# A change to a kernel

A Trainium2 kernel in raw Bass. Each change is traced through the code before it is run; then its result is given, and at the end why.

## The inputs

The reference program's inputs, by name, type and shape:

~~~text
x: float32 [16, 64, 256]
ctx_768: float32 [16, 1024, 192]
L0_xattn_Wq: float32 [256, 256]
L0_xattn_bq: float32 [256]
L0_xattn_Wk: float32 [256, 192]
L0_xattn_bk: float32 [256]
L0_xattn_Wv: float32 [256, 192]
L0_xattn_bv: float32 [256]
L0_attn_w_qkv: float32 [256, 768]
L0_attn_ln_w: float32 [256]
L0_attn_w_proj: float32 [256, 256]
L0_ffn_gate_w: float32 [8, 256]
L0_ffn_w1: float32 [8, 256, 704]
L0_ffn_w2: float32 [8, 704, 256]
L0_ffn_w3: float32 [8, 256, 704]
L0_ffn_sw1: float32 [256, 384]
L0_ffn_sw2: float32 [384, 256]
L0_ffn_sw3: float32 [256, 384]
L1_xattn_Wq: float32 [256, 256]
L1_xattn_bq: float32 [256]
L1_xattn_Wkv: float32 [512, 192]
L1_xattn_bkv: float32 [512]
L1_xattn_Wo: float32 [256, 256]
L1_xattn_bo: float32 [256]
L1_attn_attention_mask: int32 [4, 512]
L1_attn_ln_attn_g: float32 [256]
L1_attn_ln_attn_b: float32 [256]
L1_attn_Wq: float32 [256, 256]
L1_attn_bq: float32 [256]
L1_attn_Wk: float32 [256, 256]
L1_attn_bk: float32 [256]
L1_attn_Wv: float32 [256, 256]
L1_attn_bv: float32 [256]
L1_attn_ln_conv_g: float32 [256]
L1_attn_ln_conv_b: float32 [256]
L1_attn_conv_w: float32 [256, 64, 4]
L1_attn_conv_b: float32 [256]
L1_attn_ln_boom_g: float32 [256]
L1_attn_ln_boom_b: float32 [256]
L1_attn_Wb: float32 [1024, 256]
L1_attn_bb: float32 [1024]
L1_attn_Wu: float32 [256, 1024]
L1_attn_bu: float32 [256]
L1_ffn_router_W: float32 [256, 8]
L1_ffn_router_b: float32 [8]
L1_ffn_W1: float32 [8, 256, 1024]
L1_ffn_b1: float32 [8, 1024]
L1_ffn_W2: float32 [8, 1024, 256]
L1_ffn_b2: float32 [8, 256]
L2_xattn_Wq: float32 [256, 512]
L2_xattn_Wk: float32 [192, 512]
L2_xattn_Wv: float32 [192, 512]
L2_xattn_Wo: float32 [512, 256]
L2_xattn_bo: float32 [256]
L2_attn_theta_log: float32 [128]
L2_attn_nu_log: float32 [128]
L2_attn_gamma_log: float32 [128]
L2_attn_B_re: float32 [128, 256]
L2_attn_B_im: float32 [128, 256]
L2_attn_C_re: float32 [256, 128]
L2_attn_C_im: float32 [256, 128]
L2_attn_D: float32 [256]
L2_ffn_Wg: float32 [256, 8]
L2_ffn_bg: float32 [8]
L2_ffn_W1: float32 [8, 256, 1024]
L2_ffn_W2: float32 [8, 256, 1024]
L2_ffn_W3: float32 [8, 1024, 256]
L3_xattn_Wq: float32 [256, 512]
L3_xattn_Wk: float32 [192, 512]
L3_xattn_Wv: float32 [192, 512]
L3_xattn_Wo: float32 [512, 256]
L3_xattn_bo: float32 [256]
L3_attn_in_proj_w: float32 [256, 1024]
L3_attn_conv_w: float32 [512, 1, 3]
L3_attn_conv_b: float32 [512]
L3_attn_x_proj_w: float32 [512, 544]
L3_attn_dt_proj_w: float32 [512, 512]
L3_attn_dt_proj_b: float32 [512]
L3_attn_out_proj_w: float32 [512, 256]
L3_attn_A_log: float32 [512, 16]
L3_attn_D_param: float32 [512]
L3_ffn_k0: bool [512, 1024]
L3_ffn_k1: bool [1024, 1024]
L3_ffn_k2: bool [1024, 256]
L3_ffn_s0: float32 []
L3_ffn_s1: float32 []
L3_ffn_s2: float32 []
~~~

## The kernel

This version passes the check below. Parts that the changes do not touch are left out, as marked.

~~~python
import concourse.bass as bass
from concourse import mybir
from contextlib import ExitStack
F32 = mybir.dt.float32
F32R = mybir.dt.float32r
U8 = mybir.dt.uint8
I32 = mybir.dt.int32
ALU = mybir.AluOpType
ACT = mybir.ActivationFunctionType
AX = mybir.AxisListType
P = 128
B, S, D = 16, 64, 256
T = B * S
NT = T // P
DC = D // P
SK, CC = 1024, 192
C1 = CC - P
KT = SK // P
HALF = 512
HT = NT // 2
# ... lines 21 to 23 left out
class Chip:
    SEMS = 36
    def __init__(self, nc):
# ... lines 27 to 51 left out
        self.first_keys_in, self.first_context_in = nc.alloc_semaphore("first_keys_in"), nc.alloc_semaphore("first_context_in")
        self.first_keys = self.first_contexts = 0
# ... lines 54 to 62 left out
    def wait_far(self, eng):
        if self.far_loads:
            eng.wait_ge(self.far, 16 * self.far_loads)
class Stage:
    def __init__(self, chip):
        self.chip, self.nc = chip, chip.nc
        self.mine = list(chip.sets[chip.stages % 2])
        self.other = chip.sets[(chip.stages + 1) % 2]
        self.first = chip.stages == 0
        chip.stages += 1
        self.stack = ExitStack()
# ... lines 74 to 78 left out
    def sbuf(self, *shape, dtype=F32):
        self.chip.names = n = self.chip.names + 1
        return self.stack.enter_context(self.nc.sbuf_tensor(f"buf{n}", list(shape), dtype))
    def psum(self, *shape):
        self.chip.names = n = self.chip.names + 1
        return self.stack.enter_context(self.nc.psum_tensor(f"acc{n}", list(shape), F32))
    def sems(self, n):
        return [self.mine.pop() for _ in range(n)]
# ... lines 87 to 95 left out
class Chain:
    def __init__(self, eng, sem, base=0):
        self.eng, self.sem, self.base, self.n = eng, sem, base, 0
# ... lines 99 to 102 left out
class Statistics:
    def __init__(self, chip, st, src, twice=False, ahead=False):
        self.src, self.twice, self.n, self.ahead = src, twice, chip.norm, ahead
        self.measured, self.rooted = st.sems(2)
        self.raw = st.sbuf(P, NT, 6)
    def tile(self, dve, j):
        n = self.n
        if self.ahead and j == NT - 1:
            return
        dve.bn_stats(self.raw[:, j, :], self.src[:, j, :]).then_inc(self.measured, 1)
        dve.wait_ge(self.measured, 2 * j + 1)
        dve.bn_aggr(n.mv[:, j, :], self.raw[:, j, :]).then_inc(self.measured, 1)
# ... lines 115 to 142 left out
class Ahead:
    def __init__(self, chip, st, statistics, keep, tiles):
        self.chip, self.statistics, self.keep, self.tiles = chip, statistics, keep, tiles
        self.links = 0
        self.rooted, self.inverted, self.normed, self.turned = st.sems(4)
        chip.normed_tiles = tiles
    def normalise(self, pool, tiles):
        n, s, at = self.chip.norm, self.statistics, slice(tiles.start, tiles.stop)
# ... lines 151 to 174 left out
    def turn(self, pe, acc):
# ... lines 176 to 180 left out
    def copy(self, act, acc, dst, gain=None):
        act.wait_ge(self.turned, 1)
        for c in range(DC):
            if gain is None:
                act.copy(dst[:, c, halves(0)], acc(c))
            else:
                act.activation(dst[:, c, halves(0)], acc(c), ACT.Identity, bias=gain[:, 1, c:c + 1], scale=gain[:, 0, c:c + 1])
class FirstHalf:
    def __init__(self, chip, st, statistics, keep, dst, banks):
        self.chip, self.statistics, self.keep, self.dst, self.banks = chip, statistics, keep, dst, banks
        self.scaled, self.by_act, self.by_dve, self.turned = st.sems(4)
        chip.normed_tiles = HT
    def scale(self, dve, x):
        n, at = self.chip.norm, slice(2 * x, 2 * x + 2)
# ... lines 195 to 199 left out
    def on_vector(self, dve, measure, meanwhile=None):
        n, src = self.chip.norm, self.statistics.src
# ... lines 202 to 212 left out
    def on_scalar(self, act, meanwhile=None):
        n, src = self.chip.norm, self.statistics.src
# ... lines 215 to 238 left out
class LateRows:
    def __init__(self, chip, landed):
        self.chip, self.landed = chip, landed
    def one_tile(self, dve, c, X, j):
        chip, n = self.chip, self.chip.norm
# ... lines 244 to 271 left out
class StepWeights:
    def __init__(self, chip, sb, w):
        C = 4
        self.x_part, self.dt = sb(P, C, HALF), sb(P, C, HALF)
        self.loads = [(self.x_part[:, :, :], w["L3_attn_x_proj_wT"]), (self.dt[:, :, :], w["L3_attn_dt_proj_w"])]
        self.filled, self.copied, self.kept = chip.step_filled, chip.step_copied, chip.step_kept
    def products(self, pe, banks, units):
        C = 4
# ... lines 280 to 292 left out
class FirstKeys:
    UNITS = 6
    def __init__(self, chip, sb, w):
        self.ct0, self.ct1 = sb(P, SK), sb(P, SK)
        self.Wk0, self.Wv0, self.Wkv1, self.bk = sb(P, D), sb(P, D), sb(P, D), sb(P, DC)
        self.kT, self.v = sb(P, DC, SK), sb(P, KT, D)
        q = "L1_xattn_"
        self.loads = [(self.ct0[:, :], w["ctxT"][0, 0:P])] + [(self.ct1[g * C1:g * C1 + C1, :], w["ctxT"][0, P:CC]) for g in range(2)] + [
            (self.Wk0[:, :], w[q + "Wk"][0:P]), (self.Wkv1[0:C1, :], w[q + "Wk"][P:CC]),
            (self.Wv0[:, :], w[q + "Wv"][0:P]), (self.Wkv1[C1:P, :], w[q + "Wv"][P:CC]), (self.bk[:, :], w[q + "bk"])]
        self.filled, self.ready = chip.first_kv_filled, chip.first_kv_ready
# ... lines 304 to 334 left out
class Norm:
    def __init__(self, sb):
        self.mv, self.eps, self.raw = sb(P, NT, 2), sb(P, 1), sb(P, 6)
        self.spread, self.minus_half = sb(P, NT), sb(P, NT)
        self.var, self.std, self.rstd, self.shift, self.rstd2, self.shift2 = (sb(P, NT) for _ in range(6))
def idle_products(chip, pe, acc, n):
    for _ in range(n):
        pe.matmul(acc[:, 0:D], chip.ident[:, :], chip.zeros[:, :], start=True, stop=True)
BY_SCALAR = (1, 4, 6)
BY_VECTOR = (0, 2, 3, 5, 7)
LATE_BY_SCALAR = (4, 5, 7)
LATE_BY_VECTOR = (6,)
class Features:
    def __init__(self, first, both, dve_copied, act_copied):
        self.first, self.both, self.dve_copied, self.act_copied = first, both, dve_copied, act_copied
    def wait(self, eng, h):
        if not self.first:
            eng.wait_ge(self.dve_copied, h + 1)
            eng.wait_ge(self.act_copied, h + 1)
        elif h and self.both:
            eng.wait_ge(self.dve_copied, 1)
            eng.wait_ge(self.act_copied, 1)
        elif h:
# ... lines 358 to 364 stand in the diff
    late, chip.late = chip.late, None
    rstd, shift = (n.rstd2, n.shift2) if twice else (n.rstd, n.shift)
    by_scalar, by_vector = BY_SCALAR, BY_VECTOR
    if late:
        by_scalar, by_vector, both, nbanks = LATE_BY_SCALAR, LATE_BY_VECTOR, True, nbanks + DC
# ... lines 370 to 375 stand in the diff
         steps, act_steps, last_measured, last_rooted) = st.sems(14)
        done = {"act": act_done, "dve": dve_done, "steps": steps, "act_steps": act_steps}
        early, then, at = early or {}, then or {}, at or {}
        statistics = Statistics(chip, st, stats, ahead=ahead is not None) if stats is not None else None
        next_norm = Ahead(chip, st, statistics, ahead, NT - 1) if ahead is not None else None
        features = Features(first, both, dve_copied, act_copied)
        def turn_tiles(pe, tiles):
            for j in tiles:
                if j in by_scalar:
                    pe.wait_ge(act_normed, by_scalar.index(j) + 1)
                elif j in by_vector:
# ... lines 387 to 390 left out
        def turn_rest(pe):
            if first:
                turn_tiles(pe, range(HT, NT))
                if sets:
# ... lines 395 to 406 stand in the diff
        def source(c, h):
            acc = turned[c][h][:, :]
            return acc.rearrange("p (b s) -> p b s", s=S) if callable(dst) else acc
        def copy_by_act(act, c, h):
            if gain is None:
                return act.copy(to(c, h), source(c, h))
            return act.activation(to(c, h), source(c, h), ACT.Identity, bias=gain[:, 1, c:c + 1], scale=gain[:, 0, c:c + 1])
        @block.sync
        def _(sync):
            st.clear_other_set(sync)
            chip.load_far(sync, loads)
            if also is not None:
# ... lines 419 to 421 left out
        def prepare(dve):
# ... lines 423 to 425 left out
            dve.sem_inc(prepared, 1)
        @block.vector
        def _(dve):
# ... lines 429 to 432 left out
            elif first:
                dve.bn_stats(n.raw[:, :], src[:, NT - 1, :]).then_inc(last_measured, 1)
# ... lines 435 to 437 left out
                dve.reciprocal(rstd[:, first:NT], n.std[:, first:NT]).then_inc(last_measured, 1)
                dve.wait_ge(last_measured, 3)
            for j in by_vector:
                dve.tensor_scalar(keep[:, j, :], src[:, j, :], n.mv[:, j, 0:1], rstd[:, j:j + 1],
                                  ALU.subtract, ALU.mult).then_inc(dve_normed, 1)
# ... lines 443 to 449 left out
            for h in range(0 if first else 2):
                dve.wait_ge(features_turned, 4 * h + 4)
                if gain is None:
# ... lines 453 to 456 left out
                if each_half is not None:
                    each_half(dve, h, turned, dve_copied, act_copied)
            if setup is not None and not late:
                prepare(dve)
            for i, (half, pairs, (r, w), on, write) in enumerate(jobs):
                if i in at.get("dve", {}):
# ... lines 463 to 469 stand in the diff
                work["dve"](dve)
            if statistics:
                statistics.close(dve)
        @block.scalar
        def _(act):
            def normalise(j):
                act.activation(keep[:, j, :], src[:, j, :], ACT.Identity, bias=shift[:, j:j + 1], scale=rstd[:, j:j + 1]
# ... lines 477 to 479 left out
            else:
                if first:
                    act.wait_ge(last_measured, 2)
                    act.activation(n.std[:, first:NT], n.mv[:, first:NT, 1], ACT.Sqrt, bias=n.eps[:, 0:1]).then_inc(last_rooted, 1)
# ... lines 484 to 489 left out
            for h in range(0 if first else 2):
# ... lines 491 to 494 left out
            if first and not jobs or late:
                last_half()
            for i, (half, pairs, (r, w), on, write) in enumerate(jobs):
                if first and not late and i == rest_at:
                    last_half()
                if i in at.get("act", {}):
# ... lines 501 to 507 stand in the diff
                next_norm.wait_normed(act)
            elif statistics:
                statistics.root(act)
        @block.tensor
        def _(pe):
            if not first:
                idle_products(chip, pe, banks[nbanks - 1], 1)
# ... lines 515 to 517 left out
            if setup is not None:
                pe.wait_ge(prepared, 1)
            halves_in = 0
            for i, (half, pairs, (r, w), on, write) in enumerate(jobs):
                if i == rest_at:
                    turn_rest(pe)
                if needs and i in needs:
                    if i == min(needs):
                        chip.wait_far(pe)
                    pe.wait_ge(done[jobs[needs[i]][3]], turn[needs[i]])
# ... lines 528 to 538 stand in the diff
                work["pe"](pe)
            if statistics:
                idle_products(chip, pe, work["idle"], 4)
        if "pool" in work or next_norm:
            @block.gpsimd
# ... lines 544 to 548 left out
def matmul_jobs(chip, jobs, loads, setup=None, nbanks=6, then=None, stats=None, twice=False, ahead=(), also=None, first=None,
                between=None):
    nc = chip.nc
    with Stage(chip) as st:
        banks = [st.psum(P, HALF) for _ in range(nbanks)]
        loaded, prepared, filled, act_done, dve_done, steps, act_steps, pool_steps = st.sems(8)
        done = {"act": act_done, "dve": dve_done, "steps": steps, "act_steps": act_steps, "pool_steps": pool_steps}
        then = then or {}
        turn, counts = [], {"act": 0, "dve": 0}
        for _, _, on, _ in jobs:
# ... lines 559 to 561 left out
        spare = st.psum(P, HALF)
        block = st.block()
        @block.sync
        def _(sync):
            st.clear_other_set(sync)
            for dst, src in loads[0::2]:
                sync.dma_start(dst, src).then_inc(loaded, 16)
# ... lines 569 to 573 left out
        def _(pe):
# ... lines 575 to 578 left out
            for n, (pairs, (r, w), on, write) in enumerate(jobs):
                if n >= nbanks:
                    before = jobs[n - nbanks][2]
                    pe.wait_ge(done[before], turn[n - nbanks])
# ... lines 583 to 589 left out
        def _(act):
            for dst, src in loads[1::2]:
                act.dma_start(dst, src).then_inc(loaded, 16)
# ... lines 593 to 630 left out
def rows(r):
    return r if isinstance(r, slice) else slice(0, r)
def copy_out(dst):
    def write(eng, acc):
        return eng.copy(dst, acc) if is_scalar_engine(eng) else eng.tensor_copy(dst, acc)
    return write
def is_scalar_engine(eng):
    return eng.engine == mybir.EngineType.Activation
def halves(h):
    return slice(h * HALF, (h + 1) * HALF)
# ... lines 641 to 643 left out
class Phases:
    def __init__(self, chip, sb, w):
        self.chip = chip
# ... lines 647 to 655 left out
        chip, par = self.chip, self.par
# ... lines 657 to 660 left out
        act.activation(self.size, self.rate, ACT.Exp, scale=-1.0).then_inc(chip.lam_ready, 1)
# ... lines 662 to 681 left out
    def table(self, pool):
# ... lines 683 to 687 left out
        for n in range(6):
            k = 1 << n
            a, b, u, v = cos[:, k:k + 1], sin[:, k:k + 1], cos[:, 1:k + 1], sin[:, 1:k + 1]
            t0, t1, new = self.scratch[:, 0, 0:k], self.scratch[:, 1, 0:k], slice(k + 1, 2 * k + 1)
# ... lines 692 to 701 left out
def lru(chip, X, xn, xnT, ident, w, front, ahead):
# ... lines 703 to 705 left out
    with ExitStack() as es:
        sb = buffers(chip, es)
# ... lines 708 to 814 left out
        normed_jobs(chip, X, xn, xnT, ident, [],
                    then={"act": decays}, stats=X, own=recurrence)
def front_views(chip, *shapes):
    views, at = [], 0
# ... lines 819 to 830 left out
def buffers(chip, es):
    def sb(*shape, dtype=F32):
        chip.names = n = chip.names + 1
        return es.enter_context(chip.nc.sbuf_tensor(f"buf{n}", list(shape), dtype))
    return sb
def tile(j):
    return slice(j * P, (j + 1) * P)
# ... lines 838 to 845 left out
        sb = buffers(chip, es)
# ... lines 847 to 974 left out
def conv_pool_mlp(chip, X, xn, xnT, ident, w, front, ahead):
    K, F = 4, 1024
# ... lines 977 to 979 left out
    with ExitStack() as es:
        sb = buffers(chip, es)
        H = sb(P, NT, D)
# ... lines 983 to 1115 left out
        normed_jobs(chip, H, xn, aT, ident, [], gain=gains[:, 1], stats=H, ahead=xn, own=pooled,
                    then={"act": lambda act, done: work["act"](act)})
        g = sb(P, FC, T)
        jobs = []
        for h in range(2):
            for m in range(FC):
                def write(eng, acc, m=m, h=h):
                    return eng.activation(g[:, m, halves(h)], acc, ACT.Gelu, bias=bb[:, m:m + 1])
# ... lines 1124 to 1127 left out
        normed_jobs(chip, H, xn, aT, ident, jobs, gain=gains[:, 2], rest_at=2, own=add_bias)
        jobs = []
        for j in range(NT):
            def write(eng, acc, j=j):
                if j == 0:
                    eng.wait_ge(chip.last_bias_added, 1)
                eng.tensor_tensor(X[:, j, :], X[:, j, :], H[:, j, :], ALU.add).then_inc(chip.folded, 1)
                eng.wait_ge(chip.folded, j + 1)
                return eng.tensor_tensor(X[:, j, :], X[:, j, :], acc, ALU.add)
            jobs.append(([(g[:, k, tile(j)], Wu[:, k, :]) for k in range(FC)], (P, D), "dve", write))
        matmul_jobs(chip, jobs, [], stats=X, ahead=ahead)
E = 8
def peeled(eng, n, first=1, last=0):
# ... lines 1141 to 1148 left out
    jobs = []
    for j in range(NT):
        def write(eng, acc, j=j):
            if gate_bias is None:
                return eng.tensor_copy(logits[:, j, :], acc)
            return eng.tensor_tensor(logits[:, j, :], acc, gate_bias, ALU.add)
        jobs.append((j // 4, [(xnT[:, k, tile(j)], gate[:, k, :]) for k in range(DC)], (P, E), "dve", write))
    normed_jobs(chip, X, xn, xnT, ident, jobs, loads=loads, both=True, then={"dve": lambda dve, done: chip.wait_far(dve)})
class Choice:
    def __init__(self, sb, logits, K):
        self.logits, self.K = logits, K
        self.by_expert, self.all_by_expert, self.upto = sb(P, K, E, NT), sb(P, E, NT), sb(P, E, NT)
        self.picks = self.by_expert[:, :, :, :].rearrange("p k e j -> p k j e")
        self.both = self.all_by_expert[:, :, :].rearrange("p e j -> p j e")
        self.hit, self.rest, self.ex, self.place = (sb(P, NT, E) for _ in range(4))
        self.part, self.top, self.best = sb(P, K, NT, E), sb(P, NT), sb(P, NT)
# ... lines 1165 to 1198 left out
    def rows(self, c, dve, row):
        wide = [P, self.K, NT, E]
        c.link(dve.tensor_tensor(self.part[:, :, :, :], self.picks[:, :, :, :],
                                 self.place[:, :, :].unsqueeze(1).broadcast_to(wide), ALU.mult))
        c.link(dve.tensor_reduce(row[:, :, :].rearrange("p k j -> p (k j)"),
                                 self.part[:, :, :, :].rearrange("p k j e -> p (k j) e"), AX.X, ALU.add))
    def shift(self, dve):
        return dve.tensor_tensor(self.rest[:, :, :], self.logits[:, :, :],
                                 self.top[:, :].unsqueeze(2).broadcast_to([P, NT, E]), ALU.subtract)
    def exponent(self, act):
        return act.activation(self.ex[:, :, :], self.rest[:, :, :], ACT.Exp)
    def weigh(self, c, dve, scale, over_all):
        K = self.K
# ... lines 1212 to 1224 left out
def routing_tables(sb, w, first_rows=False):
# ... lines 1226 to 1230 left out
def routed_experts(chip, X, xn, xnT, ident, logits, K, tables, width, gated, loads_of, ahead, shared=None, step=None, first_kv=None):
    nc = chip.nc
    by_products = shared is None
    bias = not gated
    M = -(-width // P)
    last = width - (M - 1) * P
# ... lines 1237 to 1239 left out
        sb = buffers(chip, es)
# ... lines 1241 to 1246 left out
        row, scale = sb(P, K, NT), sb(P, K, NT)
# ... lines 1248 to 1396 left out
                def take(n, i, x):
                    pe.wait_ge(row_in[x], i * 16 + (0 if by_products and x == 0 else 16))
                    wait_past(pe, taken_ready, n)
                    for c in range(DC):
                        ins = pe.transpose(acc_turn[:, c, :], rows_in[x][:, tile(c)], ident[:, :])
                    ins.then_inc(turned, 1)
# ... lines 1403 to 1627 left out
        sb = buffers(chip, es)
# ... lines 1629 to 1640 left out
        routed_experts(chip, X, xn, xnT, ident, logits, 2, tables, HID, True, loads_of, ahead, (s1, s3, s2, hid_s), first_kv=chip.first_kv)
# ... lines 1642 to 1647 left out
        sb = buffers(chip, es)
# ... lines 1649 to 1657 left out
        routed_experts(chip, X, xn, xnT, ident, logits, 1, tables, 1024, False, loads_of, ahead, step=chip.step_parts)
# ... lines 1659 to 1663 left out
    def __init__(self, chip, sb, w):
        self.chip, self.w = chip, w
        self.W1, self.W2 = ([sb(P, DC, self.HID) for _ in range(2)] for _ in range(2))
        self.W3 = [sb(P, self.HID // P, D) for _ in range(2)]
# ... lines 1668 to 1672 left out
def capacity_experts(chip, X, xn, xnT, ident, w, front, ahead):
    nc = chip.nc
    HID = 1024
    M = HID // P
# ... lines 1677 to 1679 left out
    K = 2
    RING = 4
    with ExitStack() as es:
        sb = buffers(chip, es)
# ... lines 1684 to 1689 left out
        row, scale = sb(P, K, NT), sb(P, K, NT)
# ... lines 1691 to 1994 left out
    Wq, bq = front_views(chip, (DC, D), (DC,))
    return (Wq, bq), [(Wq[:, :, :], w["Wq"]), (bq, w["bq"])]
def one_head_xattn(chip, X, xn, xnT, ident, w, front, ahead):
    nc = chip.nc
    PAIRS, RING = NT, 4
    TURNED, PARTS = 4, 6
    with ExitStack() as es:
        sb = buffers(chip, es)
        ctx = [[sb(P, KT, CC) for _ in range(2)] for _ in range(RING)]
        ct0, ct1 = [[sb(P, SK) for _ in range(2)] for _ in range(RING)], [[sb(P, HALF) for _ in range(2)] for _ in range(RING)]
        q0, q1, of_bias = sb(P, T), sb(P, T), sb(P, PAIRS)
# ... lines 2006 to 2026 left out
        jobs = []
        for h in range(2):
            for n, dst in enumerate((q0, q1)):
                def write(eng, acc, n=n, to=dst[:, halves(h)]):
                    if is_scalar_engine(eng):
                        return eng.activation(to, acc, ACT.Identity, bias=weights.bias[:, n:n + 1])
                    return eng.tensor_scalar(to, acc, weights.bias[:, n:n + 1], None, ALU.add)
# ... lines 2034 to 2044 left out
        with Stage(chip) as st:
# ... lines 2046 to 2084 left out
            def _(pe):
                def turn_keys():
# ... lines 2087 to 2090 left out
                    for u in range(PARTS):
# ... lines 2092 to 2096 left out
                        for q in range(4):
                            src = rest[x][:, q, :] if part == 2 else ctx[r][x][:, 4 * part + q, 0:P]
# ... lines 2099 to 2102 left out
                def scores(p):
# ... lines 2104 to 2126 left out
                def turn(p):
# ... lines 2128 to 2243 left out
class QueryWeights:
    def __init__(self, chip, sb, front):
        self.chip = chip
        self.Wq, self.bq = front
        self.Wk, self.bk = sb(P, DC, 2 * P), sb(P, DC)
        self.whole, self.bias, self.row = sb(P, DC, 2 * P), sb(P, DC), sb(P, D)
        self.const, self.spread = sb(P, 1), sb(P, 2, DC, P)
# ... lines 2251 to 2272 left out
        scale = D ** -0.5
# ... lines 2274 to 2279 left out
def load_tokens(chip, X, ident, w, load_first, load_later, weights):
    with Stage(chip) as st:
        spread, filled, phases_in = st.sems(3)
        acc_whole, acc_rest = st.psum(P, DC, 2 * P), st.psum(P, HALF)
        acc_row, acc_bias = acc_rest[:, 0:D], acc_rest[:, D:D + DC + 1]
        zeroed, eps_set, ident_in = st.sems(3)
        x_in = st.sems(4)
        spare = st.psum(P, HALF)
# ... lines 2288 to 2319 left out
        def _(sync):
# ... lines 2321 to 2324 left out
            for to, source in chip.first_loads + weights.loads(w):
                sync.dma_start(to, source).then_inc(chip.query_weights_in, 16)
            load_first(sync)
            load_later(sync)
# ... lines 2329 to 2335 stand in the diff
    ROWS = 2 * P
# ... lines 2337 to 2344 stand in the diff
        values = st.sbuf(P, HEADS // 2, P)
        acc_s = st.psum(P, KT, ROWS)
        acc_tops = st.psum(P, 4, P)
        acc_m = st.psum(P, HALF)
        acc_v, acc_sum = st.psum(P, HEADS // 2, P), st.psum(P, HEADS // 2, P)
        acc_y = acc_v[:, 0:2, :].rearrange("p i t -> p (i t)")
        spare = acc_v.rearrange("p i t -> p (i t)")
        keys_in, ctx_in = st.sems(2), st.sems(2)
        (scored, part_most, most_ready, most_turned, top_ready, top_spread, spread_copied, shifted, exp_done, adding,
         partial_ready, summed, inverse_ready, mixed, mixed_copied, values_filled, values_ready, y_filled, added,
         biased, ones_ready) = st.sems(21)
# ... lines 2356 to 2362 left out
        def _(sync):
            st.clear_other_set(sync)
            chip.load_far(sync, ahead)
            for b in range(1, B):
                x = b % 2
                if b >= 2:
                    sync.wait_ge(scored, 4 * b - 4)
                sync.dma_start(ct0[x][:, :], w["ctxT"][b, 0:P]).then_inc(keys_in[x], 16)
# ... lines 2371 to 2375 left out
                sync.dma_start(ctx[x][:, :, :], w["ctx"][b]).then_inc(ctx_in[x], 16)
# ... lines 2377 to 2400 left out
        def _(pe):
            def scores(p):
# ... lines 2403 to 2419 left out
            def turn_most(p):
                pe.wait_ge(most_ready, p + 1)
                if p:
                    pe.wait_ge(spread_copied, p)
                for u in range(2):
                    ins = pe.transpose(acc_tops[:, u, :], most[:, tile(u)], ident[:, :])
                ins.then_inc(most_turned, 1)
            def spread_top(p):
                pe.wait_ge(top_ready, p + 1)
                for u in range(2):
                    ins = pe.transpose(acc_tops[:, 2 + u, :], top[:, u:u + 1].broadcast_to([P, P]), ident[:, :])
                ins.then_inc(top_spread, 1)
# ... lines 2432 to 2468 left out
            def project_values(g):
# ... lines 2470 to 2472 left out
                for i in range(HEADS // 2):
                    for s in range(2):
                        pe.matmul(acc_v[s * C1:s * C1 + C1, i, :], Wv0[:, i, s * C1:s * C1 + C1],
                                  m0[g % 2][:, i // 2 * 4 + 2 * s + i % 2, :], start=(i == 0), stop=False)
                for i in range(HEADS // 2):
                    ins = pe.matmul(acc_v[:, i, :], Wv1[:, i, :], m1[g % 2][:, i, :], start=False,
                                    stop=(i == HEADS // 2 - 1))
                ins.then_inc(values_filled, 1)
            def project_out(g):
                pe.wait_ge(values_ready, g + 1)
                for i in range(HEADS // 2):
# ... lines 2484 to 2497 stand in the diff
                    pe.wait_ge(shifted, 2 * PAIRS - 1)
                    next_norm.turn(pe, lambda c, j: first_features[:, c, tile(j)])
                if 1 <= p <= PAIRS:
                    mix_wide(p - 1, p < PAIRS)
                    if p == PAIRS:
# ... lines 2503 to 2511 left out
        def _(act):
            def copy_top(p):
                act.wait_ge(top_spread, p + 1)
                if p:
                    act.wait_ge(shifted, 2 * p)
                act.copy(most_all[:, :], acc_tops[:, 2:4, :].rearrange("p u r -> p (u r)")).then_inc(spread_copied, 1)
            def exponent(p, n):
                t = probsT[p % 2][:, 4 * n:4 * n + 4, :]
                act.wait_ge(shifted, 2 * p + n + 1)
                act.activation(t, t, ACT.Exp).then_inc(exp_done, 1)
            def keep(p):
                g, e, at = p // 4, p % 2, p // 2 % 2 * S
                act.wait_ge(mixed, p + 1)
                if g >= 2 and p % 4 == 0:
                    act.wait_ge(values_filled, g - 1)
                act.copy(m0[g % 2][:, 4 * e:4 * e + 4, at:at + S],
                         acc_m[:, 0:2 * P].rearrange("p (h s) -> p h s", s=S))
# ... lines 2529 to 2536 stand in the diff
                if p < PAIRS:
                    exponent(p, 1)
                if p and p != PAIRS - 1:
                    keep(p - 1)
            next_norm.copy(act, lambda c: first_features[:, c, :], xnT)
# ... lines 2542 to 2544 left out
        def _(dve):
            def find_most(p):
                for n in range(2):
                    dve.wait_ge(scored, 2 * p + n + 1)
                    dve.tensor_reduce(most_of[n][:, :], acc_s[:, 4 * n:4 * n + 4, :].rearrange("p k r -> p r k"), AX.X, ALU.max
                                      ).then_inc(part_most, 1)
                dve.wait_ge(part_most, 2 * p + 2)
                dve.tensor_tensor(most[:, :], most_of[0][:, :], most_of[1][:, :], ALU.max).then_inc(most_ready, 1)
                dve.wait_ge(most_turned, p + 1)
                dve.tensor_reduce(top[:, :], acc_tops[:, 0:2, :], AX.X, ALU.max).then_inc(top_ready, 1)
            def shift(p):
                dve.wait_ge(spread_copied, p + 1)
                if p >= 2:
                    dve.wait_ge(mixed, p - 1)
                    dve.wait_ge(adding, 3 * (p - 1) - 1)
                for n in range(2):
                    dve.tensor_tensor(probsT[p % 2][:, 4 * n:4 * n + 4, :], acc_s[:, 4 * n:4 * n + 4, :],
                                      most_all[:, :].unsqueeze(1).broadcast_to([P, 4, ROWS]), ALU.subtract
                                      ).then_inc(shifted, 1)
# ... lines 2564 to 2571 left out
            def add(g):
                if g == 0:
                    dve.wait_ge(biased, 1)
                dve.wait_ge(y_filled, g + 1)
                dve.tensor_tensor(X[:, g, :], X[:, g, :], acc_y, ALU.add).then_inc(added, 1)
# ... lines 2577 to 2583 stand in the diff
                    invert(p // 4, 0)
                if p >= 4 and p % 4 == 0:
                    invert((p - 4) // 4, 1)
                if p >= 5 and p % 4 == 1:
                    keep_values((p - 5) // 4)
# ... lines 2589 to 2594 stand in the diff
def eight_head_xattn(chip, X, xn, xnT, ident, w, Wq, ahead):
    HEADS, DH = 8, 64
    INNER = HEADS * DH
    MC = INNER // P
    with ExitStack() as es:
        sb = buffers(chip, es)
# ... lines 2601 to 2606 stand in the diff
                sync.dma_start(ct1[h * C1:h * C1 + C1, :], w["ctxT"][0, P:CC, halves(h)]).then_inc(chip.first_keys_in, 16)
            sync.dma_start(ctx[:, :, :], w["ctx"][0]).then_inc(chip.first_context_in, 16)
            chip.first_keys += 3
            chip.first_contexts += 1
# ... lines 2611 to 2644 stand in the diff
def sixteen_head_xattn(chip, X, xn, xnT, ident, w, front, ahead):
    nc = chip.nc
    HEADS, DH = 16, 16
    QUADS, STEPS = B * 2, B * 4
    PER_BATCH = 4
    MORE = STEPS - FirstKeys.UNITS // 2
    UNITS = 4
    HT = KT // 2
    with ExitStack() as es:
        sb = buffers(chip, es)
        a = sb(P, B, DC, 2, S)
        Wq, bq, side = front
        kv = chip.first_kv
        Wk0, Wv0, Wkv1, bk = kv.Wk0, kv.Wv0, kv.Wkv1, kv.bk
        Wo, bias, bv = sb(P, DC, D), sb(P, D), sb(P, DC)
        own, shift = sb(P, 2 * DH), sb(P, DC, 2)
        second_ct0, second_ct1 = sb(P, SK), sb(P, SK)
        def second_batch(sync):
            sync.dma_start(second_ct0[:, :], w["ctxT"][1, 0:P]).then_inc(chip.first_keys_in, 16)
            for g in range(2):
                sync.dma_start(second_ct1[g * C1:g * C1 + C1, :], w["ctxT"][1, P:CC]).then_inc(chip.first_keys_in, 16)
# ... lines 2666 to 2669 left out
        jobs = []
        for h in range(2):
            for m in range(DC):
                def write(eng, acc, m=m, h=h):
                    src = acc.rearrange("p (b s) -> p b s", s=S)
                    for t in range(2):
                        dst = a[:, 8 * h:8 * h + 8, m, t, :]
                        if is_scalar_engine(eng):
                            ins = eng.activation(dst, src, ACT.Identity, bias=shift[:, m, t:t + 1], scale=side[:, t:t + 1])
                        else:
                            ins = eng.tensor_scalar(dst, src, bq[:, m:m + 1], side[:, t:t + 1], ALU.add, ALU.mult)
                    return ins
                jobs.append((h, [(Wq[:, k, tile(m)], xnT[:, k, halves(h)]) for k in range(DC)], (P, HALF),
                             ("dve", "act")[m], write))
        normed_jobs(chip, X, xn, xnT, ident, jobs,
                    loads=[(Wo[:, :, :], w["Wo"]), (bias[:, :], w["bo"].partition_broadcast(P)),
                           (own[:, :], w["own_channels"]), (bv[:, :], w["bv"])], setup=shifts, also=second_batch,
                    then={"dve": lambda dve, done: chip.wait_far(dve)})
        with Stage(chip) as st:
            ct0, ct1 = [kv.ct0, second_ct0], [kv.ct1, second_ct1]
# ... lines 2690 to 2692 left out
            probsT = st.sbuf(P, 2, UNITS, HT, P)
# ... lines 2694 to 2698 left out
            acc_s = [st.psum(P, HALF) for _ in range(UNITS)]
# ... lines 2700 to 2703 left out
            ctx_in = st.sems(2)
# ... lines 2705 to 2709 left out
            def bank(n):
                return acc_k[:, :] if n % 2 else acc_s[0][:, :]
# ... lines 2712 to 2749 left out
            def _(pe):
# ... lines 2751 to 2774 left out
                def scores(s):
# ... lines 2776 to 2787 left out
                def turn(s, i):
# ... lines 2789 to 2846 left out
            def _(act):
                def project_out(n):
                    b, j = n // 2 // PER_BATCH, n // 2 % PER_BATCH
                    act.wait_ge(kv_filled, after_first(n + 1))
                    if n % 2:
                        if j == 0 and b >= 2:
                            act.wait_ge(scored, UNITS * PER_BATCH * (b - 1))
                        act.activation(kT[b % 2][:, j // 2, halves(j % 2)], bank(n), ACT.Identity,
                                       bias=bk[:, j // 2:j // 2 + 1]).then_inc(kv_ready, 1)
# ... lines 2856 to 2951 left out
def selective_scan(chip, X, xn, xnT, ident, w, front, ahead):
    nc = chip.nc
    CH, NS = 512, 16
    C = CH // P
    with ExitStack() as es:
        sb = buffers(chip, es)
# ... lines 2958 to 2961 left out
        Wo = sb(P, C, D)
# ... lines 2963 to 2968 left out
        with ExitStack() as inner:
# ... lines 2970 to 2975 left out
            def prepared_by_halves(st, turned, banks, features, act_steps, statistics, next_norm):
                (filled, u_kept, act_kept, convolved, activated, links, projected, rows_kept, rows_turned, rows_ready, rates_ready,
                 magnitude, exp_done, raised, log_done, du_ready, turned_back, copied, last_copied, kept) = st.sems(20)
                RING, EARLY_GATES = 4, 2
# ... lines 2980 to 3214 left out
        ROUNDS, UNITS = C // 2 * NS, C * NS
# ... lines 3216 to 3388 left out
    DH = 16
    GROUPS = NT
    with ExitStack() as es:
        sb = buffers(chip, es)
# ... lines 3393 to 3664 left out
    chip = Chip(nc)
    with ExitStack() as es:
        X = es.enter_context(nc.sbuf_tensor("x_tokens", [P, NT, D], F32))
        xn = es.enter_context(nc.sbuf_tensor("xn_tokens", [P, NT, D], F32))
        xnT = es.enter_context(nc.sbuf_tensor("xn_features", [P, DC, T], F32))
        ident = es.enter_context(nc.sbuf_tensor("identity", [P, P], F32))
        zeros = chip.zeros = es.enter_context(nc.sbuf_tensor("zeros", [P, D], F32))
        chip.sent_rows = nc.dram_tensor("rows_sent", [TILES * P, D], F32, kind="Internal").ap()
        chip.done_rows = nc.dram_tensor("rows_done", [TILES * P, D], F32, kind="Internal").ap()
        slots = E * int(T / E * 1.25)
        chip.slots_sent = nc.dram_tensor("slots_sent", [slots + E * T, D], F32, kind="Internal").ap()
        chip.slots_done = nc.dram_tensor("slots_done", [slots - slots // E + 1, D], F32, kind="Internal").ap()
        chip.slots_early = nc.dram_tensor("slots_early", [slots - 2 * (slots // E) + 1, D], F32, kind="Internal").ap()
        chip.chosen_rows = nc.dram_tensor("chosen_rows", [P, NT], F32, kind="Internal").ap()
        chip.sent, chip.done = (r.rearrange("(n p) d -> n p d", p=P) for r in (chip.sent_rows, chip.done_rows))
        chip.norm = Norm(buffers(chip, es))
        chip.late_rows = es.enter_context(nc.sbuf_tensor("late_rows", [P, HT, D], F32))
        chip.row_int = es.enter_context(nc.sbuf_tensor("row_int", [P, 2, NT], I32))
        chip.late_scale = es.enter_context(nc.sbuf_tensor("late_scale", [P, HT], F32))
        chip.phases = Phases(chip, buffers(chip, es), w)
        chip.front = es.enter_context(nc.sbuf_tensor("first_weights", [P, FRONT], F32))
# ... lines 3686 to 3689 left out
        chip.first_loads = fronts[0][1]
        chip.ident = ident
        chip.out = out
        chip.step_weights = nc.dram_tensor("step_weights", [P, 4, HALF], F32, kind="Internal").ap()
# ... lines 3694 to 3856 left out
~~~

## The check

Each version is built for the chip and then run in the instruction-level simulator with its race detector on. The run must end, and the outputs must be finite and agree with the reference within bounds. A version can fail by a data race, a semaphore race, a deadlock, NaN or inf, wrong values, a read of memory that it has not written, or a refusal by the build. The simulator fills memory that was never written with NaN and refuses most reads of bytes that still belong to an earlier tile.

## Change 1, to the kernel above

~~~diff
--- before.py
+++ after.py
@@ -358,7 +358,7 @@
             eng.wait_ge(self.act_copied, DC)
 def normed_jobs(chip, src, keep, dst, ident, jobs, loads=(), gain=None, twice=False, sets=(), setup=None, early=None,
                 at=None, then=None, nbanks=4, also=None, stats=None, own=None, each_half=None, rest_at=None, ahead=None, both=False,
-                needs=None):
+                needs=None, room=None):
     nc = chip.nc
     n = chip.norm
     first, chip.normed_tiles = chip.normed_tiles, 0
@@ -370,6 +370,7 @@
     elif first:
         by_scalar, by_vector = (), tuple(range(first, NT))
     with Stage(chip) as st:
+        scores = room.take(st) if room else None
         turned = [[None if late and h == 0 else st.psum(P, HALF) for h in range(2)] for c in range(DC)]
         banks = [st.psum(P, HALF) for _ in range(nbanks)]
         (cleared, dve_normed, act_normed, features_turned, dve_copied, act_copied, prepared, filled, act_done, dve_done,
@@ -395,12 +396,21 @@
                     pe.wait_ge(cleared, len(sets))
         features.turn_rest = turn_rest
         work = own(st, turned, banks, features, act_steps, statistics, next_norm) if own is not None else {}
+        if room:
+            room.settle(scores, turned, banks)
+            at = room.at
         turn, counts = [], {"act": 0, "dve": 0}
         for _, _, _, on, _ in jobs:
             counts[on] += 1
             turn.append(counts[on])
         if rest_at is None:
             rest_at = next((i for i, job in enumerate(jobs) if job[0]), len(jobs))
+        def bank(i):
+            return room.banks[i] if room else banks[i % nbanks]
+        def before(i):
+            return room.before[i] if room else i - nbanks if i >= nbanks else None
+        def wait_written(pe, i):
+            pe.wait_ge(done[jobs[i][3]], turn[i])
         block = st.block()
         def to(c, h):
             return dst(c, h) if callable(dst) else dst[:, c, halves(h)]
@@ -463,7 +473,7 @@
                     at["dve"][i](dve, done)
                 if on == "dve":
                     dve.wait_ge(filled, i + 1)
-                    write(dve, banks[i % nbanks][rows(r), 0:w]).then_inc(dve_done, 1)
+                    write(dve, bank(i)[rows(r), 0:w]).then_inc(dve_done, 1)
             if "dve" in then:
                 then["dve"](dve, done)
             if "dve" in work:
@@ -501,7 +511,7 @@
                     at["act"][i](act, done)
                 if on == "act":
                     act.wait_ge(filled, i + 1)
-                    write(act, banks[i % nbanks][rows(r), 0:w]).then_inc(act_done, 1)
+                    write(act, bank(i)[rows(r), 0:w]).then_inc(act_done, 1)
             if "act" in then:
                 then["act"](act, done)
             if next_norm:
@@ -528,11 +538,12 @@
                 if half + 1 > halves_in:
                     halves_in = half + 1
                     features.wait(pe, half)
-                if i >= nbanks:
-                    before = jobs[i - nbanks][3]
-                    pe.wait_ge(done[before], turn[i - nbanks])
+                if i in at.get("pe", {}):
+                    at["pe"][i](pe, wait_written)
+                if before(i) is not None:
+                    wait_written(pe, before(i))
                 for k, (lhsT, rhs) in enumerate(pairs):
-                    ins = pe.matmul(banks[i % nbanks][rows(r), 0:w], lhsT, rhs, start=(k == 0),
+                    ins = pe.matmul(bank(i)[rows(r), 0:w], lhsT, rhs, start=(k == 0),
                                     stop=(k == len(pairs) - 1))
                 ins.then_inc(filled, 1)
             if "pe" in work:
@@ -2329,7 +2340,7 @@
             sync.wait_ge(zeroed, 1)
             sync.wait_ge(ident_in, 16)
             chip.wait_far(sync)
-def attend_eight(chip, X, xn, xnT, q0, q1, Wv0, Wv1, Wo, bias, first, w, ident, ahead):
+def attend_eight(chip, X, xn, xnT, q0, q1, Wv0, Wv1, Wo, bias, first, first_scores, w, ident, ahead):
     nc = chip.nc
     HEADS = 8
     PAIRS = B * 2
@@ -2337,8 +2348,8 @@
     TURN_AT, SPREAD_AT = 5, 7
     with Stage(chip) as st:
         ct0, ct1, ctx = [first[0], st.sbuf(P, SK)], [first[1], st.sbuf(P, HALF)], [first[2], st.sbuf(P, KT, CC)]
-        probsT = [st.sbuf(P, KT, ROWS) for _ in range(2)]
-        most_of, most, top, most_all = [st.sbuf(P, ROWS) for _ in range(2)], st.sbuf(P, ROWS), st.sbuf(P, 2), st.sbuf(P, ROWS)
+        probsT = [first_scores.probsT, st.sbuf(P, KT, ROWS)]
+        most_of, most, top, most_all = first_scores.most_of, first_scores.most, first_scores.top, first_scores.most_all
         quarters, halves_of, partial = st.sbuf(P, 4, ROWS), st.sbuf(P, 2, ROWS), [st.sbuf(P, ROWS) for _ in range(2)]
         ones, inverse = st.sbuf(P, S), st.sbuf(P, HEADS // 2, P)
         m0, m1 = [st.sbuf(P, HEADS, P) for _ in range(2)], [st.sbuf(P, HEADS // 2, P) for _ in range(2)]
@@ -2484,14 +2495,12 @@
                     ins = pe.matmul(acc_y, values[:, i, :], Wo[:, i, :], start=(i == 0), stop=(i == HEADS // 2 - 1))
                 ins.then_inc(y_filled, 1)
             for p in range(PAIRS + 3):
-                if p < PAIRS:
+                if p == 0:
+                    pe.sem_inc(scored, 2)
+                    pe.sem_inc(most_turned, 1)
+                    pe.sem_inc(top_spread, 1)
+                elif p < PAIRS:
                     scores(p)
-                if p == 0:
-                    idle_products(chip, pe, spare, 3)
-                    turn_most(0)
-                    idle_products(chip, pe, spare, 1)
-                    spread_top(0)
-                    idle_products(chip, pe, spare, 3)
                 if p >= 6 and p % 4 == 2:
                     project_out((p - 6) // 4)
                 if p == PAIRS:
@@ -2529,8 +2538,11 @@
                 act.copy(m1[g % 2][:, 2 * e:2 * e + 2, at:at + S],
                          acc_m[:, 2 * P:3 * P].rearrange("p (h s) -> p h s", s=S)).then_inc(mixed_copied, 1)
             for p in range(PAIRS + 1):
+                if p == 0:
+                    act.sem_inc(spread_copied, 1)
+                elif p < PAIRS:
+                    copy_top(p)
                 if p < PAIRS:
-                    copy_top(p)
                     exponent(p, 0)
                 if p == PAIRS - 1:
                     keep(p - 1)
@@ -2577,7 +2589,12 @@
                 dve.wait_ge(added, g + 1)
                 statistics.tile(dve, g)
             for p in range(PAIRS + 3):
-                if p < PAIRS:
+                if p == 0:
+                    dve.sem_inc(part_most, 2)
+                    dve.sem_inc(most_ready, 1)
+                    dve.sem_inc(top_ready, 1)
+                    dve.sem_inc(shifted, 2)
+                elif p < PAIRS:
                     find_most(p)
                     shift(p)
                 if p % 4 == 2 and p < PAIRS:
@@ -2589,6 +2606,80 @@
                 if p >= 6 and p % 4 == 2:
                     add((p - 6) // 4)
             statistics.close(dve)
+class FirstScores:
+    SCORES_AT, FIND_AT, TURN_AT, TOP_AT, SPREAD_AT, SHIFT_AT, FREE_AT = 14, 15, 16, 17, 18, 19, 22
+    def __init__(self, chip, sb, ident, ct0, ct1, q0, q1):
+        self.chip, self.ident, self.ct0, self.ct1, self.q0, self.q1 = chip, ident, ct0, ct1, q0, q1
+        self.most_of, self.most, self.top = [sb(P, 2 * P) for _ in range(2)], sb(P, 2 * P), sb(P, 2)
+        self.most_all, self.probsT = sb(P, 2 * P), sb(P, KT, 2 * P)
+    def take(self, st):
+        (self.scored, self.part_most, self.most_ready, self.most_turned, self.top_ready, self.top_spread, self.spread_copied
+         ) = st.sems(7)
+        return st.psum(P, KT, 2 * P)
+    def settle(self, scores, turned, banks):
+        self.acc_s = scores
+        quarter = [scores[:, 2 * n:2 * n + 2, :].rearrange("p k r -> p (k r)") for n in range(4)]
+        t0, t1, b0, b1 = turned[0][1][:, :], turned[1][1][:, :], banks[0][:, :], banks[1][:, :]
+        self.acc_tops = b1.rearrange("p (u r) -> p u r", u=4)
+        self.banks = quarter + [b0, b1] + quarter + [t0, t1, b0, b1]
+        self.before = [None] * 6 + [0, 1, 2, 3, None, None, 4, 5]
+        self.banks += [t0, t1, b0, t0, t1, b0, t0, t1, b1, b0]
+        self.before += [10, 11, 12, 14, 15, 16, 17, 18, None, 19]
+        last = {id(t0): 20, id(t1): 21, id(b1): 22, id(b0): 23}
+        for i in range(24, 40):
+            bank = (t0, t1, b1, b0)[i % 4]
+            self.banks.append(bank)
+            self.before.append(last[id(bank)])
+            last[id(bank)] = i
+        self.at = {"pe": {self.SCORES_AT: self.score, self.TURN_AT: self.turn_most, self.SPREAD_AT: self.spread_top,
+                          self.FREE_AT: self.wait_tops},
+                   "dve": {self.FIND_AT: self.find_most, self.TOP_AT: self.find_top, self.SHIFT_AT: self.shift},
+                   "act": {self.SPREAD_AT: self.copy_top}}
+    def score(self, pe, wait_written):
+        for i in (11, 12):
+            wait_written(pe, i)
+        pe.wait_ge(self.chip.first_keys_in, 16 * self.chip.first_keys)
+        for n in range(KT):
+            pe.matmul(self.acc_s[:, n, :], self.ct0[:, tile(n // 2 % 2 * 4 + n // 4 * 2 + n % 2)], self.q0[:, 0, 0:4, :],
+                      start=(n % 2 == 0), stop=False)
+        for n in range(2):
+            for i in range(2):
+                for h in range(2):
+                    at = slice(h * C1, h * C1 + C1)
+                    ins = pe.matmul(self.acc_s[:, 4 * n + 2 * h + i, :], self.ct1[at, tile(2 * n + i)], self.q1[at, 0, 0:4, :],
+                                    start=False, stop=(i == 1))
+            ins.then_inc(self.scored, 1)
+    def find_most(self, dve, done):
+        for n in range(2):
+            dve.wait_ge(self.scored, n + 1)
+            dve.tensor_reduce(self.most_of[n][:, :], self.acc_s[:, 4 * n:4 * n + 4, :].rearrange("p k r -> p r k"), AX.X, ALU.max
+                              ).then_inc(self.part_most, 1)
+        dve.wait_ge(self.part_most, 2)
+        dve.tensor_tensor(self.most[:, :], self.most_of[0][:, :], self.most_of[1][:, :], ALU.max).then_inc(self.most_ready, 1)
+    def turn_most(self, pe, wait_written):
+        wait_written(pe, 13)
+        pe.wait_ge(self.most_ready, 1)
+        for u in range(2):
+            ins = pe.transpose(self.acc_tops[:, u, :], self.most[:, tile(u)], self.ident[:, :])
+        ins.then_inc(self.most_turned, 1)
+    def find_top(self, dve, done):
+        dve.wait_ge(self.most_turned, 1)
+        dve.tensor_reduce(self.top[:, :], self.acc_tops[:, 0:2, :], AX.X, ALU.max).then_inc(self.top_ready, 1)
+    def spread_top(self, pe, wait_written):
+        pe.wait_ge(self.top_ready, 1)
+        for u in range(2):
+            ins = pe.transpose(self.acc_tops[:, 2 + u, :], self.top[:, u:u + 1].broadcast_to([P, P]), self.ident[:, :])
+        ins.then_inc(self.top_spread, 1)
+    def copy_top(self, act, done):
+        act.wait_ge(self.top_spread, 1)
+        act.copy(self.most_all[:, :], self.acc_tops[:, 2:4, :].rearrange("p u r -> p (u r)")).then_inc(self.spread_copied, 1)
+    def wait_tops(self, pe, wait_written):
+        pe.wait_ge(self.spread_copied, 1)
+    def shift(self, dve, done):
+        dve.wait_ge(self.spread_copied, 1)
+        for n in range(2):
+            dve.tensor_tensor(self.probsT[:, 4 * n:4 * n + 4, :], self.acc_s[:, 4 * n:4 * n + 4, :],
+                              self.most_all[:, :].unsqueeze(1).broadcast_to([P, 4, 2 * P]), ALU.subtract)
 def eight_head_xattn_front(chip, w):
     (Wq,) = front_views(chip, (DC, 8 * S))
     return Wq, [(Wq[:, :, :], w["Wq"])]
@@ -2601,6 +2692,7 @@
         q0, q1 = sb(P, B, HEADS, S), sb(P, B, HEADS, S)
         Wv0, Wv1, Wo, bias = sb(P, MC, P), sb(P, MC, P), sb(P, MC, D), sb(P, D)
         ct0, ct1, ctx = sb(P, SK), sb(P, HALF), sb(P, KT, CC)
+        first_scores = FirstScores(chip, sb, ident, ct0, ct1, q0, q1)
         def first_batch(sync):
             sync.dma_start(ct0[:, :], w["ctxT"][0, 0:P]).then_inc(chip.first_keys_in, 16)
             for h in range(2):
@@ -2611,34 +2703,41 @@
         with ExitStack() as inner:
             ib = buffers(chip, inner)
             qT, WkT = ib(P, MC, T), ib(P, MC, 2 * P)
-            jobs = []
-            for h in range(2):
-                for m in range(MC):
-                    def write(eng, acc, m=m, h=h):
-                        dst = qT[:, m, halves(h)]
-                        if is_scalar_engine(eng):
-                            return eng.activation(dst, acc, ACT.Copy, scale=DH ** -0.5)
-                        return eng.tensor_scalar(dst, acc, DH ** -0.5, None, ALU.mult)
-                    jobs.append((h, [(Wq[:, k, tile(m)], xnT[:, k, halves(h)]) for k in range(DC)], (P, HALF),
-                                 ("act", "dve")[m % 2], write))
-            needs = {}
-            for i in range(MC):
+            jobs, needs, query = [], {}, {}
+            def queries(m, h):
+                def write(eng, acc):
+                    dst = qT[:, m, halves(h)]
+                    if is_scalar_engine(eng):
+                        return eng.activation(dst, acc, ACT.Copy, scale=DH ** -0.5)
+                    return eng.tensor_scalar(dst, acc, DH ** -0.5, None, ALU.mult)
+                query[m, h] = len(jobs)
+                jobs.append((h, [(Wq[:, k, tile(m)], xnT[:, k, halves(h)]) for k in range(DC)], (P, HALF),
+                             ("act", "dve")[m % 2], write))
+            def keyed(i, h):
                 for t, qd in enumerate((q0, q1)):
-                    for h in range(2):
-                        for e in range(2):
-                            at = slice(e * DH, e * DH + DH)
-                            def write(eng, acc, qd=qd, n=2 * i + e, h=h):
-                                dst = qd[:, 8 * h:8 * h + 8, n, :]
-                                src = acc.rearrange("p (b s) -> p b s", s=S)
-                                return eng.copy(dst, src) if is_scalar_engine(eng) else eng.tensor_copy(dst, src)
-                            needs[len(jobs)] = h * MC + i
-                            jobs.append((1, [(WkT[at, i, tile(t)], qT[at, i, halves(h)])], (P, HALF),
-                                         ("act", "dve")[e], write))
+                    for e in range(2):
+                        at = slice(e * DH, e * DH + DH)
+                        def write(eng, acc, qd=qd, n=2 * i + e):
+                            dst = qd[:, 8 * h:8 * h + 8, n, :]
+                            src = acc.rearrange("p (b s) -> p b s", s=S)
+                            return eng.copy(dst, src) if is_scalar_engine(eng) else eng.tensor_copy(dst, src)
+                        needs[len(jobs)] = query[i, h]
+                        by = "act" if 18 <= len(jobs) < 22 else ("act", "dve")[e]
+                        jobs.append((1, [(WkT[at, i, tile(t)], qT[at, i, halves(h)])], (P, HALF), by, write))
+            for m in range(MC):
+                queries(m, 0)
+            queries(0, 1)
+            keyed(0, 0)
+            keyed(1, 0)
+            for m in range(1, MC):
+                queries(m, 1)
+            for i, h in ((2, 0), (3, 0), (0, 1), (1, 1), (2, 1), (3, 1)):
+                keyed(i, h)
             normed_jobs(chip, X, xn, xnT, ident, jobs,
                         loads=[(WkT[:, :, :], w["WkT"]), (Wv0[:, :, :], w["Wv0"]), (Wv1[:, :, :], w["Wv1"]),
                                (Wo[:, :, :], w["Wo"]), (bias[:, :], w["bo"].partition_broadcast(P))],
-                        then={"dve": lambda dve, done: chip.wait_far(dve)}, also=first_batch, needs=needs)
-        attend_eight(chip, X, xn, xnT, q0, q1, Wv0, Wv1, Wo, bias, (ct0, ct1, ctx), w, ident, ahead)
+                        then={"dve": lambda dve, done: chip.wait_far(dve)}, also=first_batch, needs=needs, nbanks=0, room=first_scores)
+        attend_eight(chip, X, xn, xnT, q0, q1, Wv0, Wv1, Wo, bias, (ct0, ct1, ctx), first_scores, w, ident, ahead)
 def sixteen_head_xattn_front(chip, w):
     Wq, bq, side = front_views(chip, (DC, D), (DC,), (2,))
     return (Wq, bq, side), [(Wq[:, :, :], w["Wq"]), (bq, w["bq"]), (side, w["side"])]
~~~

### Trace

1. Hunks, in order.
 - `normed_jobs` gains `room=None`. `room.take(st)` takes 7 semaphores and PSUM `(P, KT, 2*P)`.
 - `room.settle(...)` supplies the bank and predecessor lists, and `at = room.at`. `bank`, `before` and `wait_written` replace `i % nbanks`, and PE gains hooks.
 - `attend_eight` takes `probsT[0]`, `most_of`, `most`, `top` and `most_all` from `first_scores`. Pair 0 becomes `sem_inc`s on PE, ACT and DVE.
 - `FirstScores` is new.
 - `eight_head_xattn` reorders its 40 jobs and passes `nbanks=0, room=first_scores`.

2. Job order.
 - 0-3 are `queries(m, 0)` and 4 is `queries(0, 1)`.
 - 5-8 are `keyed(0,0)` and 9-12 are `keyed(1,0)`.
 - 13-15 are `queries(1..3, 1)`.
 - 16-19 are `keyed(2,0)` and 20-23 are `keyed(3,0)`.
 - 24-39 are the h=1 keyed groups.
 - Engines alternate act/dve by m or e, except that 18-21 are all act. 13 and 15 are dve, 14 is act, 22 is act, 23 is dve.
 - Each `write` picks its operation by engine, so the override is legal.

3. Does `nbanks=0` leave `banks[0]` missing? The printed line `by_scalar, by_vector, both, nbanks = LATE_BY_SCALAR, LATE_BY_VECTOR, True, nbanks + DC` gives 2 when `chip.late` is set. `turned[c][0]` is then None, and `settle` uses only `turned[0][1]` and `turned[1][1]`. PSUM is 8*256*4 = 8 KiB (4 banks) + 2 + 2 = 8 banks, exactly full. Whether `chip.late` is set before this layer is in left-out lines. If it were not, `banks[0]` would raise an index error. The printed lines do not show that case.

4. Bank tables.
 - Quarters take 0-3 and 6-9, with 6-9 after 0-3.
 - b0: 4, 12, 16, 19, 23. Their `before` entries are None, 4, 12, 16, 19.
 - b1: 5, 13, 22, with None, 5, None.
 - t0: 10, 14, 17, 20, with None, 10, 14, 17.
 - t1: 11, 15, 18, 21, with None, 11, 15, 18.
 - From 24 the cycle t0, t1, b1, b0 starts from 20, 21, 22, 23.
 - Lengths are 14 + 10 + 16 = 40. All agree.

5. Are t0 and t1 free at 10 and 11, where `before` is None? They held the turned late half. `rest_at` is 4, so PE runs `turn_rest`, then `features.wait(pe, 1)`. With `both`, that waits `dve_copied` and `act_copied` at 1. Both copies out are therefore finished before job 4, hence before 10.

6. Is b1 free between 13 and 22? `turn_most` waits `wait_written(pe, 13)`. `spread_top` waits `top_ready`, set by the DVE reduction that read columns 0:2. ACT reads 2:4 and raises `spread_copied`; `wait_tops` waits for it before 22. No two engines overlap on that bank.

7. `score`, hook at 14, waits for written 11 (act) and 12 (dve). Act has by then written 0, 2, 4, 5, 7, 9, 11, and dve 1, 3, 6, 8, 10, 12, so quarters 6-9 are empty. `q0[:, 0, 0:4, :]` needs heads 0-3, half 0, which are jobs 5-12: all written. The keys are covered by `16 * self.chip.first_keys`. `first_batch` runs in the sync function, which stands before the tensor function, as `load_far` does for `wait_far(pe)`.

8. Accumulation. Even n starts and clears its bank's bits; odd n then overwrites where the bits are clear, which the Trainium skill's PSUM page gives as the rule for a matmul without the first flag. The ct1 products go to `4n+2h+i`. For that index the ct0 tile is h*4 + 2n + i, and `tile(2n+i)` in half h of ct1 is the same key tile 4h+2n+i. Row tile h=0 writes bank 2n and h=1 writes bank 2n+1, so the different row tiles of these ct1 products never meet in one bank. `scored` = 1 covers indices 0-3, which are what `find_most` reads first.

9. Can the hooks deadlock?
 - DVE: writes 12 and 13, `find_most` (needs PE's hook at 14), write 15, `find_top` (needs PE's hook at 16), write 17, `shift` (needs ACT's hook at 18), then 23.
 - PE: score, 14, 15, then `turn_most` needs 13 and `most_ready`. Both precede DVE's write 15, so no circle.
 - PE 17 needs written 14 (act). PE's hook at 18 needs `top_ready`, before DVE's write 17. Job 18 needs written 15.
 - ACT's `copy_top` follows write 16 and needs only the hook at 18.
 - PE 19, 20, 21 need 16, 17, 18. The hook at 22 needs `copy_top`; 23 needs 19, an act write. Every edge points backward.
 - Before job 4, PE needs no writes, so ACT's early `last_half` is reached.

10. `needs`: 5-8 need 0, 9-12 need 1, 16-19 need 2, 20-23 need 3, and 24 onward need 4, 13, 14, 15. All are earlier jobs, and `min(needs)` is 5, where `wait_far` covers WkT.

11. `shift` has no increment; who orders it before `exponent(0, 0)`? `dve.sem_inc(shifted, 2)` alone would not be a completion signal: the PSUM page warns that sequencer increments are not. But the tensor_tensors stand before DVE jobs 23, 25 and on, whose `dve_done` increments are on engine instructions in the same FIFO queue, and the stage then ends. PE waits `done` at 27 (before 23) and later. The same stage end must already carry the last q0/q1 writes (36-39), which nothing in the stage awaits. The block's end lines are left out.

12. Pair 0 counts. `scored` 2, `part_most` 2, `most_ready` 1, `most_turned` 1, `top_ready` 1, `top_spread` 1, `spread_copied` 1 and `shifted` 2 equal what the removed work gave. Pair 1 then waits `scored` 3 and 4, `part_most` 4, `most_turned` 2, `spread_copied` 2. Each semaphore keeps its one incrementing engine. `copy_top(1)` overwrites `most_all` after `shifted` 2; the real reader ended a stage earlier. Sync reloads ct0[0] at `scored` 4, after pair 1. The removed idle products wrote only `spare`, and `project_values` restarts that bank with `start=(i == 0)`. Bodies of `scores` and `mix_wide` are partly left out.

13. Space: the attend stage's set is unchanged. The projection stage gains 8192 + 4*1024 + 8 bytes beside qT 16 KiB and WkT 4 KiB, less than the attend stage's own buffers (ct0, ct1, ctx, second probsT, m0, m1 and more). Semaphores: 7 + 14 = 21, against 25 printed in attend plus its statistics. Operands: `shift` has one PSUM and one SBUF input, and no Pool access to PSUM is added.

14. No fault follows from the printed lines. The riskiest access is the transpose into b1 at 16-18, closed by `wait_written(pe, 13)` and `wait_tops`. Next is the cross-stage `probsT`, resting on the stage end. The forecast is a pass, with residual doubt on `chip.late` and the block end.

Verdict before the run: it passes the check (chance of passing: 82 in 100).

### Result

The version passed the check.

## Why change 1 passed

A near version failed with a data race:

~~~text
RaceCondition: Single-core race (core 0)
READ(buf379) without proper synchronization with prior op WRITE(buf379) which is DVE instruction #1408, but this READ is only synchronized with DVE instructions through #1407.
Prior Instruction I-13407 : DVE TensorCopy wait:S[stage_0_21]>=11 out=[dt.float32@buf379_set+192:[[8192, 128], [512, 8], [1, 64]]] in=[dt.float32@acc397_set:[[512, 128], [1, 512]]]  update:S[stage_0_19]++1
[cut]
~~~

From that version to this one:

~~~diff
--- before.py
+++ after.py
@@ -2637,5 +2637,5 @@
                    "act": {self.SPREAD_AT: self.copy_top}}
     def score(self, pe, wait_written):
-        for i in range(6, 10):
+        for i in (11, 12):
             wait_written(pe, i)
         pe.wait_ge(self.chip.first_keys_in, 16 * self.chip.first_keys)
~~~

The easiest place to break is `score`, which runs on PE before job 14 and reads the `q0` and `q1` bytes that ACT and DVE have only just copied out. For pair 0, heads 0 to 3, `q0` is written by jobs 5, 6, 9 and 10, and `q1` by jobs 7, 8, 11 and 12. Odd jobs here are ACT's and even ones DVE's. `for i in (11, 12): wait_written(pe, i)` waits for the last of these jobs on each engine, and each queue runs in order, so all eight writes are finished. The same wait shows the quarters that jobs 6 to 9 filled empty.

The near version waited `range(6, 10)`: enough for the PSUM quarters, but only up to DVE job 8 and ACT job 9. The message fits DVE job 10: it waits for 11, which is `i + 1`, and writes at offset 192, which is 3 × 64, head 3, with 8 batches of step 512. It is the DVE write right after job 8, hence "only synchronized with DVE instructions through #1407". `buf379` is likely `q0`; the cut message does not print the reader. No other PE wait before `score` covers job 10, since job 14's own wait on 10 comes after the hook.

The rule comes from code and message: a reader must be ordered after the last write to its operands by each engine, here by a wait. The chip was not run.

The trace in hindsight. The forecast was right. Step 7 decided it: it ties the wait on 11 and 12 to both the operands and the empty quarters. Its words "`q0[:, 0, 0:4, :]` needs heads 0-3, half 0, which are jobs 5-12" are false: jobs 5, 6, 9 and 10 write `q0`, while 7, 8, 11 and 12 write `q1`. The conclusion stands, because all eight are awaited. Steps 3, 11 and 12 rested partly on left-out lines: whether `chip.late` is set, what ends a block, and the bodies of `scores` and `mix_wide`. The pass settles the first two doubts for this check: `banks[0]` exists, and no race was reported on `probsT` across the stages.

To carry over. When work is moved between jobs that recycle PSUM banks, check its waits twice: for the banks it overwrites, and for the last write by each engine to every operand it reads.
